# A change to a kernel

A Trainium2 kernel in raw Bass for eight cores. Each change is traced through the code before it is run; then its result is given, and at the end why.

## The inputs

From the reference program:

~~~python
kernel_name = 'mk_sandwich_d1_jaxref_1024_d296aa'
def setup_inputs(seed: int = 0):
    np.random.seed(seed)
    _w = jnp.asarray
    def _L0_attn_setup():
        import jax, jax.numpy as jnp
        import numpy as np
        D = 1024
        H = 16
        S = 2048
        B = 2
        LN_EPS = 1e-05
        key = jax.random.key(seed)
        ks = jax.random.split(key, 8)
        x = jax.random.normal(ks[0], (B, S, D), dtype=jnp.float32)
        W_w = jax.random.normal(ks[1], (3 * D, D), dtype=jnp.float32) * 0.02
        W_b = jnp.zeros((3 * D,), dtype=jnp.float32)
        proj_w = jax.random.normal(ks[2], (D, D), dtype=jnp.float32) * 0.02
        proj_b = jnp.zeros((D,), dtype=jnp.float32)
        ln_g = jnp.ones((D,), dtype=jnp.float32)
        ln_b = jnp.zeros((D,), dtype=jnp.float32)
        rpb = jax.random.normal(ks[3], (2 * S - 1, H), dtype=jnp.float32)
        return {'x': x, 'W_w': W_w, 'W_b': W_b, 'proj_w': proj_w, 'proj_b': proj_b, 'ln_g': ln_g, 'ln_b': ln_b, 'rpb': rpb}
    _L0_attn_in = _L0_attn_setup()
    def _L0_ffn_setup():
        import jax, jax.numpy as jnp
        import numpy as np
        HIDDEN = 1024
        INNER = 4096
        def _weight_quant(w):
            scale = 1.0 / jnp.clip(jnp.mean(jnp.abs(w)), 1e-05)
            wq = jnp.clip(jnp.round(w * scale), -1.0, 1.0) / scale
            return w + jax.lax.stop_gradient(wq - w)
        def _act_quant(x):
            scale = 127.0 / jnp.clip(jnp.max(jnp.abs(x), axis=-1, keepdims=True), 1e-05)
            xq = jnp.clip(jnp.round(x * scale), -128.0, 127.0) / scale
            return x + jax.lax.stop_gradient(xq - x)
        def _bitlinear(x, w):
            return jnp.einsum('bsi,oi->bso', _act_quant(x), _weight_quant(w))
        key = jax.random.key(seed)
        k0, k1, k2, k3 = jax.random.split(key, 4)
        x = jax.random.normal(k0, (4, 2048, HIDDEN), dtype=jnp.float32)
        w_gate = jax.random.normal(k1, (INNER, HIDDEN), dtype=jnp.float32) / np.sqrt(HIDDEN)
        w_up = jax.random.normal(k2, (INNER, HIDDEN), dtype=jnp.float32) / np.sqrt(HIDDEN)
        w_down = jax.random.normal(k3, (HIDDEN, INNER), dtype=jnp.float32) / np.sqrt(INNER)
        return {'x': x, 'w_gate': w_gate, 'w_up': w_up, 'w_down': w_down}
    _L0_ffn_in = _L0_ffn_setup()
    _d = {
        "L0_attn_x": _L0_attn_in["x"],
        "L0_attn_W_w": _L0_attn_in["W_w"],
        "L0_attn_W_b": _L0_attn_in["W_b"],
        "L0_attn_proj_w": _L0_attn_in["proj_w"],
        "L0_attn_proj_b": _L0_attn_in["proj_b"],
        "L0_attn_ln_g": _L0_attn_in["ln_g"],
        "L0_attn_ln_b": _L0_attn_in["ln_b"],
        "L0_attn_rpb": _L0_attn_in["rpb"],
        "L0_ffn_w_gate": _L0_ffn_in["w_gate"],
        "L0_ffn_w_up": _L0_ffn_in["w_up"],
        "L0_ffn_w_down": _L0_ffn_in["w_down"],
    }
    _x0 = _d["L0_attn_x"]
    _d["L0_attn_x"] = jax.random.normal(jax.random.fold_in(jax.random.key(seed), 1), (8, 2048, 1024), dtype=_x0.dtype)
    del _x0
    return _d
~~~

## The kernel

This version passes the check below. Parts that the changes do not touch are left out, as marked.

~~~python
import numpy as np
from contextlib import ExitStack
import concourse.bass as bass
import concourse.mybir as mybir
from concourse.ap import AP
from concourse.bass_utils import run_bass_kernel_spmd
from concourse.alu_op_type import AluOpType
F32 = mybir.dt.float32
BF16 = mybir.dt.bfloat16
F8 = mybir.dt.float8e4
I32 = mybir.dt.int32
AF = mybir.ActivationFunctionType
AX = mybir.AxisListType
OP = AluOpType
D = 1024
H = 16
INNER = 4096
S = 2048
NT = S // 128
# ... lines 20 to 25 stand in the diff
LAG = 2
def first_of_quarter(gg):
    return GROUPS[gg][2] == 0
# ... lines 29 to 32 left out
def end_of_quarter(q):
    return PER_PAIR * (q // 4) + (4, 12, 24, 40)[q % 4]
def columns(gg):
    _, qd, kt = GROUPS[gg]
    j = max(0, kt - 4 * qd)
    return 512 - 128 * j, 128 * j
# ... lines 39 to 44 stand in the diff
        order += [("q", 0, f), ("k", 0, f)]
# ... lines 46 to 56 stand in the diff
    return max(SMALL.index(("q", hp, qd)), SMALL.index(("k", hp, qd))) + 1
class Own:
    def __init__(self, sem):
        self.sem = sem
        self.n = 0
    def inc(self, ins):
        self.n += 1
        ins.then_inc(self.sem, 1)
    def wait(self, E):
        E.wait_ge(self.sem, self.n)
def build():
    nc = bass.Bass("TRN2", target_bir_lowering=False)
    def din(name, shape):
        return nc.dram_tensor(name, shape, F32, kind="ExternalInput").ap()
    x_in = din("x", [S, D])
# ... lines 72 to 76 left out
    projb_row = din("projb_row", [1, D])
    lng_row = din("lng_row", [1, D])
    lnb_row = din("lnb_row", [1, D])
    rpbmt = din("rpbmt", [H * R])
    wgT = din("wgT", [D, INNER])
    wuT = din("wuT", [D, INNER])
    wdT = din("wdT", [INNER, D])
    id_in = din("id_in", [128, 128])
    j_in = din("j_in", [128, 64])
    mask_in = din("mask_in", [128, 128])
# ... lines 87 to 93 stand in the diff
        def sem(nm):
            return st.enter_context(nc.semaphore(nm))
        def sems(nm, n):
            return [sem(nm + str(i)) for i in range(n)]
        v_own, a_own, p_own = sem("v_own"), sem("a_own"), sem("p_own")
        l_const, l_id, l_j, v_set, l_bv, l_rpb = (sem("l_const"), sem("l_id"), sem("l_j"), sem("v_set"), sem("l_bv"),
                                                  sem("l_rpb"))
        l_x, v_mvx, p_rsx, v_xn = sems("l_x", 4), sem("v_mvx"), sem("p_rsx"), sem("v_xn")
        t_xtr, a_xtr, l_wv, t_v, v_v = sem("t_xtr"), sem("a_xtr"), sem("l_wv"), sem("t_v"), sem("v_v")
        l_wqk, t_sm, a_sm = sems("l_wqk", 2), sem("t_sm"), sem("a_sm")
# ... lines 104 to 113 stand in the diff
                                                sem("a_xi"), sem("v_xq"))
        l_xt, l_gt = sem("l_xt"), sems("l_gt", 4)
        t_gu, a_silu, v_prod, v_sg, a_gi, v_gq = (sem("t_gu"), sem("a_silu"), sem("v_prod"), sem("v_sg"),
                                                  sem("a_gi"), sem("v_gq"))
        v_mvo, p_rso, a_o, p_fin, s_out = sem("v_mvo"), sem("p_rso"), sem("a_o"), sem("p_fin"), sem("s_out")
        place, offset = {}, {}
        def region(start, parts):
            for nm, shape, dt, size in parts:
                n = size * int(np.prod(shape[1:]))
                start = (start + 31) // 32 * 32
                place[nm] = nc.alloc_sbuf_tensor_at(nm, shape, dt, offset=start)
                offset[nm] = start
                start += n
# ... lines 127 to 133 stand in the diff
            ("mv1", [128, 2], F32, 4), ("rs1", [128, 1], F32, 4), ("mv2", [128, 2], F32, 4), ("rs2", [128, 1], F32, 4),
            ("mv3", [128, 2], F32, 4), ("rs3", [128, 1], F32, 4), ("c2", [128, NT], F32, 4), ("sx", [128, NT], F32, 4),
            ("rsg", [128, NT], F32, 4), ("rsu", [128, NT], F32, 4), ("mx", [128, 2, 4], F32, 4), ("mg", [128, 2], F32, 4),
            ("sg", [128, NT], F32, 4), ("rsd", [128, NT], F32, 4), ("mvo", [128, 2], F32, 4), ("rso", [128, 1], F32, 4),
            ("bo", [128, 1], F32, 4), ("to", [128, 1], F32, 4)])
# ... lines 139 to 144 stand in the diff
        e5 = region(e4, [("p_sb", [128, 3, 2, 512], BF16, 2), ("osb", [128, 512], F32, 4),
                         ("rec", [128, 512], F32, 4), ("wqk_bf", [128, 2, 2, 8, 128], BF16, 2), ("chunk", [128, 4, D], F32, 4),
# ... lines 147 to 162 stand in the diff
            "mv1", "rs1", "mv2", "rs2", "mv3", "rs3", "c2", "sx", "rsg", "rsu"))
        (mx, mg, sg, rsd, mvo, rso, bo, to) = (place[n] for n in ("mx", "mg", "sg", "rsd", "mvo", "rso", "bo", "to"))
        (oT, wproj_bf, wg_sb, x_sb, wv_bf, xn_fm, wu_sb, v_sb, k_sb, w2) = (place[n] for n in (
            "oT", "wproj_bf", "wg_sb", "x_sb", "wv_bf", "xn_fm", "wu_sb", "v_sb", "k_sb", "w2"))
        (p_sb, wqk_bf, osb, rec, chunk, c1, stage, xn_bf, bv_bc) = (place[n] for n in (
# ... lines 168 to 174 stand in the diff
            ps_v = [psum(m, f"ps_v{i}", [128, D]) for i in range(2)]
            ps_tr = [psum(m, f"ps_tr{i}", [128, D], BF16) for i in range(2)]
            ps_sm = [psum(m, f"ps_sm{i}", [128, 512]) for i in range(2)]
        with ExitStack() as m:
            ps_s = [psum(m, f"ps_s{i}", [128, 2, 512]) for i in range(2)]
            ps_o = psum(m, "ps_o", [128, 512])
            ps_den = psum(m, "ps_den", [128, 512])
        with ExitStack() as m:
# ... lines 183 to 190 stand in the diff
            return u - 128
        def row_block(mat, i):
            if mat == 2:
                return i * 128 * D, D
            return (i // 4) * 128 * INNER + (i % 4) * 1024, INNER
        def sync_program(E):
            for t in range(4):
                E.dma_start(out=x_sb[:, t, :], in_=x_in[t * 128:(t + 1) * 128, :]).then_inc(l_x[t], 16)
            E.dma_start(out=wb_sb[:], in_=wb_pc).then_inc(l_const, 16)
            E.dma_start(out=mask_sb[:], in_=mask_in).then_inc(l_const, 16)
            E.dma_start(out=bv_bc[:], in_=AP(wbv_row.tensor, 0, [[0, 128], [1, D]])).then_inc(l_bv, 16)
# ... lines 202 to 211 stand in the diff
                load_block(t - 4)
            def store_block(u):
                _, mat, i = unit(u)
                at, step = row_block(mat, i)
                k = staged(u)
# ... lines 217 to 253 stand in the diff
                E.dma_start(out=wd_sb[:, pi % 4, :, :],
                            in_=AP(wd_dram.tensor, (pi % 8) * 512 * D, [[D, 128], [128 * D, 4], [1, D]])
                            ).then_inc(l_wd[pi % 4], 16)
            def load_x(t):
                if t < NT:
                    E.wait_ge(v_x1, t)
                    E.dma_start(out=xr[:], in_=x_in[t * 128:(t + 1) * 128, :]).then_inc(l_xr, 16)
            def store_out(t):
                E.wait_ge(p_fin, t + 1)
                E.dma_start(out=out[t * 128:(t + 1) * 128, :], in_=ob[:]).then_inc(s_out, 16)
            def transpose_xq(t):
                E.wait_ge(v_xq, t + 1)
                if t >= 2:
                    E.wait_ge(t_gu, 8 * (t - 1))
                E.dma_start(out=xq_fm[:, t % 2, :, :], in_=xq_tm[:], transpose=True).then_inc(l_xt, 16)
            def transpose_gu(t, j):
                E.wait_ge(v_gq, 4 * t + j + 1)
# ... lines 271 to 280 stand in the diff
                transpose_gu(t - 1, 0)
                transpose_gu(t - 1, 1)
                if t >= 2:
# ... lines 284 to 296 left out
        def gpsimd_program(E):
# ... lines 298 to 306 left out
            def mask_bias(hp):
# ... lines 308 to 310 left out
                E.tensor_tensor(w2[:, hp % 2, 0:128], w2[:, hp % 2, 0:128], mask_sb[:], OP.add).then_inc(p_w2, 1)
            E.dma_start(out=id_bf[:], in_=id_in).then_inc(l_id, 16)
# ... lines 313 to 315 left out
            E.dma_start(out=j_bf[:], in_=j_in).then_inc(l_j, 16)
# ... lines 317 to 319 left out
            for t in range(NT):
                E.wait_ge(v_mvx, t + 1)
                own.inc(E.tensor_scalar(rsx[:, t:t + 1], mvx[:, t, 1:2], 1e-5, None, OP.add))
                own.wait(E)
                own.inc(E.tensor_tensor(rsx[:, t:t + 1], rsx[:, t:t + 1], neghalf[:], OP.pow))
                own.wait(E)
                own.inc(E.tensor_scalar(nbx[:, t:t + 1], mvx[:, t, 0:1], -1.0, None, OP.mult))
                own.wait(E)
                E.tensor_tensor(nbx[:, t:t + 1], nbx[:, t:t + 1], rsx[:, t:t + 1], OP.mult).then_inc(p_rsx, 1)
            def normalize(quarter):
                hp, qd = divmod(quarter, 4)
# ... lines 331 to 336 stand in the diff
            mask_bias(0)
            mask_bias(1)
            E.wait_ge(t_sm, small_done(0, 3))
            load_qk(2)
# ... lines 341 to 346 stand in the diff
                if hp + 2 < NP:
                    E.wait_ge(t_s, PER_PAIR * (hp + 1))
                    load_bias(hp + 2)
# ... lines 350 to 360 stand in the diff
                own.wait(E)
                own.inc(E.tensor_tensor(to[:], to[:], rsd[:, t:t + 1], OP.mult))
                own.wait(E)
                own.inc(E.tensor_scalar(to[:], to[:], 1e-5, None, OP.add))
                own.wait(E)
                own.inc(E.tensor_tensor(to[:], to[:], neghalf[:], OP.pow))
                own.wait(E)
                own.inc(E.tensor_tensor(rso[:], to[:], rsd[:, t:t + 1], OP.mult))
                own.wait(E)
                own.inc(E.tensor_tensor(to[:], mvo[:, 0:1], rso[:], OP.mult))
                own.wait(E)
                E.tensor_tensor(bo[:], c2[:, t:t + 1], to[:], OP.subtract).then_inc(p_rso, 1)
            def add_residual(t):
                E.wait_ge(a_o, t + 1)
# ... lines 375 to 385 stand in the diff
                if t + 1 < NT:
                    rstd(t + 1, mv1, rs1, v_mv1, p_rs1)
                    rstd(t + 1, mv2, rs2, v_mv2, p_rs2)
                    rstd(t + 1, mv3, rs3, v_mv3, p_rs3)
                    add_bias(t + 2)
        def tensor_program(E):
            E.wait_ge(l_id, 16)
            E.wait_ge(v_set, 1)
            def transpose_x(t):
                E.wait_ge(v_xn, t + 1)
                if t >= 2:
                    E.wait_ge(a_xtr, t - 1)
                for c in range(8):
                    mm = E.transpose(ps_tr[t % 2][:, c * 128:(c + 1) * 128], xn_bf[:, t % 2, c * 128:(c + 1) * 128], id_bf[:])
                mm.then_inc(t_xtr, 1)
            def values(t):
# ... lines 402 to 406 left out
                for kc in range(8):
                    for fh in range(2):
                        mm = E.matmul(ps_v[t % 2][:, fh * 512:(fh + 1) * 512], xn_fm[:, kc, t * 128:(t + 1) * 128],
                                      wv_bf[:, kc, fh * 512:(fh + 1) * 512], start=(kc == 0), stop=(kc == 7))
                mm.then_inc(t_v, 1)
            def small(n):
# ... lines 413 to 418 stand in the diff
                for kc in range(8):
                    mm = E.matmul(ps_sm[n % 2][:], wqk_bf[:, a % 2, "qk".index(kind), kc, :],
                                  xn_fm[:, kc, f * 512:(f + 1) * 512], start=(kc == 0), stop=(kc == 7))
                mm.then_inc(t_sm, 1)
# ... lines 423 to 433 left out
            def scores(gg):
                hp, qd, kt = GROUPS[gg]
# ... lines 436 to 442 left out
                if first_of_quarter(gg):
                    E.wait_ge(a_sm, small_done(hp, qd))
# ... lines 445 to 451 left out
                for s in range(2):
                    for c in range(2):
                        mm = E.matmul(ps_s[gg % 2][64 * c:64 * c + 64, s, 0:n], j_bf[64 * s:64 * s + 64, :],
                                      w2[64 * s:64 * s + 64, hp % 2, b0 + 64 - 64 * c:b0 + 64 - 64 * c + n],
                                      start=False, stop=True)
                mm.then_inc(t_s, 1)
            def weigh_values(gg):
                hp, qd, kt = GROUPS[gg]
# ... lines 460 to 462 left out
                if kt == 0:
                    if quarter == 0:
                        E.wait_ge(a_xtr, NT)
                    else:
                        E.wait_ge(a_ln, quarter)
                        E.wait_ge(a_osb, quarter)
                first, last = kt == 0, kt == 4 * qd + 3
                for s in range(2):
                    E.matmul(ps_o[64 * s:64 * s + 64, j:512], v_sb[:, kt, hp * 128 + 64 * s:hp * 128 + 64 * s + 64],
                             p_sb[:, gg % 3, s, 0:n], start=first, stop=last)
                for s in range(2):
# ... lines 474 to 479 stand in the diff
                    scores(gg)
# ... lines 481 to 495 stand in the diff
                    E.wait_ge(l_xt, 16 * (t + 1))
                if i >= 2:
                    E.wait_ge(a_silu, i - 1)
# ... lines 499 to 502 left out
                for kc in range(8):
                    mm = E.matmul(ps_u[k % 2][:], xq_fm[:, t % 2, kc, :], wu_sb[:, kc, k * 512:(k + 1) * 512],
                                  start=(kc == 0), stop=(kc == 7))
                mm.then_inc(t_gu, 1)
            def down(t, i):
# ... lines 508 to 512 left out
                for kc in range(4 * i, 4 * i + 4):
                    for fh in range(2):
                        mm = E.matmul(ps_dn[:, fh * 512:(fh + 1) * 512], gq_fm[:, kc, :],
# ... lines 516 to 542 stand in the diff
                E.bn_stats(st6[:, t % 2, 0:6], x_sb[:, t % 4, 0:512])
                own.inc(E.bn_stats(st6[:, t % 2, 6:12], x_sb[:, t % 4, 512:1024]))
                own.wait(E)
                E.bn_aggr(mvx[:, t, :], st6[:, t % 2, :]).then_inc(v_mvx, 1)
            def norm_x(t):
# ... lines 548 to 550 left out
                E.tensor_scalar(xn_bf[:, t % 2, :], x_sb[:, t % 4, :], mvx[:, t, 0:1], rsx[:, t:t + 1],
                                OP.subtract, OP.mult).then_inc(v_xn, 1)
            def keep_values(t):
                E.wait_ge(t_v, t + 1)
                if t == 0:
# ... lines 556 to 573 stand in the diff
                    E.tensor_reduce(wsum[:, mat:mat + 1], wacc[:, mat, :], AX.X, OP.add).then_inc(v_wsum, 1)
            def below(u):
                _, mat, i = unit(u)
# ... lines 577 to 598 stand in the diff
                    sum_block(u)
                    return
                below(u)
# ... lines 602 to 606 left out
            for t in range(NT):
# ... lines 608 to 610 left out
                if t == 0:
                    E.wait_ge(l_const, 32)
                    E.tensor_scalar(wbq_sb[:], wb_sb[:, 0:8], 1.0 / 32.0, None, OP.mult).then_inc(v_set, 1)
# ... lines 614 to 618 left out
                keep_values(t)
            for u in range(U_EARLY, NU):
                weight_unit(u)
# ... lines 622 to 630 stand in the diff
                own.wait(E)
                E.bn_aggr(mv[:], st6[:, 0, :]).then_inc(done, 1)
            def stats_y(t):
                E.wait_ge(v_y, 2 * t + 2)
                row_stats(yb, mv1, v_mv1)
            def norm_y(t):
                E.wait_ge(p_rs1, t + 1)
                own.inc(E.scalar_tensor_tensor(yb[:], yb[:], mv1[:, 0:1], g_bc[:], OP.subtract, OP.mult))
                own.wait(E)
                own.inc(E.scalar_tensor_tensor(yb[:], yb[:], rs1[:], b_bc[:], OP.mult, OP.add))
                own.wait(E)
# ... lines 642 to 648 stand in the diff
                E.scalar_tensor_tensor(x1b[:, t % 3, :], yb[:], rs2[:], xr[:], OP.mult, OP.add).then_inc(v_x1, 1)
                E.wait_ge(v_x1, t + 1)
                row_stats(x1b[:, t % 3, :], mv3, v_mv3)
            def scale_x1(t):
                s1 = sx[:, t:t + 1]
                E.wait_ge(p_rs3, t + 1)
                own.inc(E.tensor_scalar(yb[:], x1b[:, t % 3, :], mv3[:, 0:1], rs3[:], OP.subtract, OP.mult))
                own.wait(E)
                own.inc(E.reduce_max(s1, yb[:], axis=AX.X, apply_absolute_value=True))
                own.wait(E)
                own.inc(E.tensor_scalar(s1, s1, 1e-5, None, OP.max))
                own.wait(E)
                E.scalar_tensor_tensor(rsg[:, t:t + 1], s1, 1.0 / 127.0, mw[:, 0:1], OP.mult, OP.mult)
                own.inc(E.scalar_tensor_tensor(rsu[:, t:t + 1], s1, 1.0 / 127.0, mw[:, 1:2], OP.mult, OP.mult))
                own.wait(E)
                own.inc(E.reciprocal(s1, s1))
# ... lines 665 to 673 stand in the diff
                if t and k % 2 == 0:
                    E.wait_ge(v_gq, 4 * (t - 1) + k // 2 + 1)
                E.tensor_tensor(gu[:, k * 512:(k + 1) * 512], g_act[:, k % 2, :], ps_u[k % 2][:], OP.mult).then_inc(v_prod, 1)
# ... lines 677 to 681 left out
            def scale_gu(t):
                own.wait(E)
                own.inc(E.reduce_max(mg[:, 0:1], mx[:, t % 2, :], axis=AX.X))
                own.wait(E)
                own.inc(E.tensor_scalar(mg[:, 1:2], mg[:, 0:1], rsu[:, t:t + 1], 1e-5, OP.mult, OP.max))
                own.wait(E)
                E.scalar_tensor_tensor(rsd[:, t:t + 1], mg[:, 1:2], 1.0 / 127.0, mw[:, 2:3], OP.mult, OP.mult)
                own.inc(E.reciprocal(mg[:, 0:1], mg[:, 1:2]))
                own.wait(E)
                E.scalar_tensor_tensor(sg[:, t:t + 1], mg[:, 0:1], 127.0, rsu[:, t:t + 1], OP.mult, OP.mult).then_inc(v_sg, 1)
            def round_gu(t, j):
# ... lines 693 to 697 left out
                E.tensor_copy(gq_tm[:, j % 2, :], gu_i[:, j * 1024:(j + 1) * 1024]).then_inc(v_gq, 1)
            def stats_out(t):
                E.wait_ge(t_wd, 8 * t + 8)
# ... lines 701 to 714 stand in the diff
                    product(t, 0)
                if t >= 2:
# ... lines 717 to 755 left out
        def scalar_program(E):
            own = Own(a_own)
            def keep_small(n):
                kind, a, f = SMALL[n]
                E.wait_ge(t_sm, n + 1)
                cols = slice(f * 512, (f + 1) * 512)
# ... lines 762 to 767 stand in the diff
                    E.activation(k_sb[:, a % 2, cols], ps_sm[n % 2][:], AF.Identity, bias=wb_sb[:, 8 + a:9 + a], scale=1.0
                                 ).then_inc(a_sm, 1)
            for t in range(NT):
                E.wait_ge(t_xtr, t + 1)
                E.activation(xn_fm[:, :, t * 128:(t + 1) * 128], ps_tr[t % 2][:].rearrange("p (a b) -> p a b", a=8),
                             AF.Identity, scale=1.0).then_inc(a_xtr, 1)
# ... lines 774 to 780 left out
            def exp_scores(gg):
                n, _ = columns(gg)
                E.wait_ge(t_s, gg + 1)
                if gg >= 3:
                    E.wait_ge(t_pv, gg - 2)
                E.activation(p_sb[:, gg % 3, :, 0:n], ps_s[gg % 2][:, :, 0:n], AF.Exp, scale=1.0).then_inc(a_exp, 1)
            def take_output(quarter):
                E.wait_ge(t_pv, end_of_quarter(quarter))
                if quarter:
                    E.wait_ge(p_o, quarter)
                E.activation(rec[:], ps_den[:], AF.Ln, scale=1.0).then_inc(a_ln, 1)
# ... lines 792 to 810 stand in the diff
                E.activation(yb_i[:], yb[:], AF.Identity, scale=sx[:, t:t + 1]).then_inc(a_xi, 1)
            def silu(t, k):
# ... lines 813 to 816 left out
                E.activation(g_act[:, k % 2, :], ps_g[k % 2][:], AF.Silu, scale=rsg[:, t:t + 1]).then_inc(a_silu, 1)
            def integers_gu(t, j):
                if j == 0:
                    E.wait_ge(v_sg, t + 1)
                cols = slice(j * 1024, (j + 1) * 1024)
                E.activation(gu_i[:, cols], gu[:, cols], AF.Identity, scale=sg[:, t:t + 1]).then_inc(a_gi, 1)
            def scale_out(t):
                E.wait_ge(p_rso, t + 1)
# ... lines 825 to 833 stand in the diff
                if t >= 2:
                    scale_out(t - 2)
# ... lines 836 to 909 left out
~~~

## The check

Each version is built for the chip and then run in the instruction-level simulator with its race detector on. The run must end, and the outputs must be finite and agree with the reference within bounds. A version can fail by a data race, a semaphore race, a deadlock, NaN or inf, wrong values, a read of memory that it has not written, or a refusal by the build. The simulator fills memory that was never written with NaN and refuses most reads of bytes that still belong to an earlier tile.

## Change 1, to the kernel above

~~~diff
--- before.py
+++ after.py
@@ -20,6 +20,7 @@
 NP = H // 2
 R = 2 * S - 1
 NEG = -1.0e30
+MAGIC = 12582912.0
 GROUPS = [(hp, qd, kt) for hp in range(NP) for qd in range(4) for kt in range(4 * qd + 4)]
 NG = len(GROUPS)
 PER_PAIR = NG // NP
@@ -39,6 +40,20 @@
 UNITS = [("sum", 0), ("sum", 1), ("sum", 2), ("quant", 0), ("quant", 1), ("quant", 2)]
 NU = 32 * len(UNITS)
 U_EARLY = 10
+def block_slots():
+    order = list(range(4, 12)) + list(range(4))
+    slots = [u % 4 if u < 14 or u >= 96 else order[(u - 14) % 12] for u in range(NU)]
+    before, turn, last, count = [], [], {}, {}
+    for u, k in enumerate(slots):
+        before.append(last.get(k))
+        count[k] = count.get(k, 0) + 1
+        turn.append(count[k])
+        last[k] = u
+    return slots, before, turn
+SLOT, BEFORE, TURN = block_slots()
+MEAN_AT = (112, 165, 218)
+FIRST_PROJ = PER_PAIR * (NP - 1) + 11
+UP_AT = PER_PAIR * (NP - 1) + 6
 def small_uses():
     order, at = [], {}
     for f in range(4):
@@ -46,11 +61,14 @@
     for gg in range(NG):
         hp, qd, kt = GROUPS[gg]
         if hp + 1 < NP and kt == 2 * qd + 1:
-            at[gg] = len(order)
+            at.setdefault(gg, []).append(len(order))
             order.append(("k", hp + 1, qd))
         if hp + 1 < NP and last_of_quarter(gg):
-            at[gg] = len(order)
+            at.setdefault(gg, []).append(len(order))
             order.append(("q", hp + 1, qd))
+        if gg in MEAN_AT:
+            at.setdefault(gg, []).append(len(order))
+            order.append(("mean", MEAN_AT.index(gg), 0))
     return order, at
 SMALL, SMALL_AT = small_uses()
 def small_done(hp, qd):
@@ -87,7 +105,6 @@
     out = nc.dram_tensor("out", [S, D], F32, kind="ExternalOutput").ap()
     rpb_dram = nc.dram_tensor("rpb_bf", [H * R], BF16, kind="Internal").ap()
     wu_dram = nc.dram_tensor("wu_q", [D, INNER], F8, kind="Internal").ap()
-    mean_dram = nc.dram_tensor("mean_w", [3, 128], F32, kind="Internal").ap()
     wd_dram = nc.dram_tensor("wd_q", [INNER, D], F8, kind="Internal").ap()
     st = ExitStack()
     with st:
@@ -104,10 +121,10 @@
         l_w2, p_w2 = sems("l_w2", 2), sem("p_w2")
         t_s, a_exp, t_pv, a_ln, a_rec, a_osb, p_o = (sem("t_s"), sem("a_exp"), sem("t_pv"), sem("a_ln"),
                                                      sem("a_rec"), sem("a_osb"), sem("p_o"))
-        l_ch, v_wu, v_c1, s_st = sems("l_ch", 4), sem("v_wu"), sem("v_c1"), sems("s_st", 4)
-        v_wsum, s_mean, l_mean, v_mean = sem("v_wsum"), sem("s_mean"), sem("l_mean"), sem("v_mean")
+        l_ch, v_wu, v_c1, s_st = sems("l_ch", 12), sem("v_wu"), sem("v_c1"), sems("s_st", 4)
+        v_wsum, v_mean = sem("v_wsum"), sem("v_mean")
         l_wp, l_wu, l_wd, t_wd = sem("l_wp"), sem("l_wu"), sems("l_wd", 4), sem("t_wd")
-        l_bc, l_xr, a_xpb, p_xpb = sem("l_bc"), sem("l_xr"), sem("a_xpb"), sem("p_xpb")
+        l_bc, l_first, l_xr, a_xpb, p_xpb = sem("l_bc"), sem("l_first"), sem("l_xr"), sem("a_xpb"), sem("p_xpb")
         t_pj, v_y, v_mv1, p_rs1, v_mv2, p_rs2 = (sem("t_pj"), sem("v_y"), sem("v_mv1"), sem("p_rs1"),
                                                  sem("v_mv2"), sem("p_rs2"))
         v_x1, v_mv3, p_rs3, v_sx, a_xi, v_xq = (sem("v_x1"), sem("v_mv3"), sem("p_rs3"), sem("v_sx"),
@@ -127,7 +144,7 @@
             return start
         e0 = region(16512, [
             ("id_bf", [128, 128], BF16, 2), ("j_bf", [128, 64], BF16, 2), ("ones_bf", [128, 64], BF16, 2),
-            ("wrow", [128, 3, 128], F32, 4), ("wb_sb", [128, 24], F32, 4), ("wbq_sb", [128, 8], F32, 4),
+            ("ones_f", [128, 128], F32, 4), ("wb_sb", [128, 24], F32, 4), ("wbq_sb", [128, 8], F32, 4),
             ("neghalf", [128, 1], F32, 4), ("mvx", [128, NT, 2], F32, 4), ("rsx", [128, NT], F32, 4),
             ("nbx", [128, NT], F32, 4), ("st6", [128, 2, 12], F32, 4), ("wacc", [128, 3, 32], F32, 4),
             ("wsum", [128, 3], F32, 4), ("mw", [128, 3], F32, 4), ("th", [128, 3], F32, 4), ("nth", [128, 3], F32, 4),
@@ -139,6 +156,7 @@
         e1 = region(e0, [("oT", [128, NP, S], BF16, 2), ("wproj_bf", [128, 8, D], BF16, 2)])
         e2 = region(e1, [("wg_sb", [128, 8, INNER], F8, 1)])
         region(e1, [("x_sb", [128, 4, D], F32, 4), ("wv_bf", [128, 8, D], BF16, 2)])
+        region(e1, [("chunk_more", [128, 8, D], F32, 4)])
         e3 = region(e2, [("xn_fm", [128, 8, S], BF16, 2)])
         region(e2, [("wu_sb", [128, 8, INNER], F8, 1)])
         e4 = region(e3, [("v_sb", [128, NT, D], BF16, 2), ("k_sb", [128, 2, S], BF16, 2), ("w2", [128, 2, S + 64], BF16, 2)])
@@ -147,16 +165,19 @@
                          ("c1", [128, 2, D], BF16, 2), ("stage", [128, 4, D], F8, 1)])
         region(e4, [("xn_bf", [128, 2, D], BF16, 2), ("bv_bc", [128, D], F32, 4)])
         e6 = region(e5, [("mask_sb", [128, 128], F32, 4)])
-        e7 = region(e3, [("wd_sb", [128, 4, 4, D], F8, 1), ("xr", [128, D], F32, 4), ("yb", [128, D], F32, 4),
-                         ("x1b", [128, 3, D], F32, 4), ("xq_tm", [128, D], BF16, 2), ("xq_fm", [128, 2, 8, 128], BF16, 2),
-                         ("gu", [128, INNER], F32, 4), ("g_act", [128, 2, 512], BF16, 2), ("gq_tm", [128, 2, D], BF16, 2),
-                         ("gq_fm", [128, 32, 128], BF16, 2), ("ob", [128, D], F32, 4),
-                         ("g_bc", [128, D], F32, 4), ("b_bc", [128, D], F32, 4), ("pb_bc", [128, D], F32, 4)])
-        assert max(e6, e7) <= 229344, (e6, e7)
+        region(offset["v_sb"], [("wd_sb", [128, 4, 4, D], F8, 1), ("gu", [128, INNER], F32, 4)])
+        region(offset["k_sb"], [("xr", [128, D], F32, 4), ("gq_tm", [128, 2, D], BF16, 2)])
+        region(offset["w2"], [("pb_bc", [128, D], F32, 4)])
+        region(offset["w2"] + 2 * (S + 64), [("ob", [128, D], F32, 4)])
+        region(offset["p_sb"], [("gq_fm", [128, 32, 128], BF16, 2)])
+        region(offset["wqk_bf"], [("g_bc", [128, D], F32, 4), ("b_bc", [128, D], F32, 4)])
+        region(offset["chunk"], [("yb", [128, D], F32, 4), ("x1b", [128, 3, D], F32, 4)])
+        region(offset["c1"], [("xq_tm", [128, D], BF16, 2), ("xq_fm", [128, 2, 8, 128], BF16, 2), ("g_act", [128, 2, 512], BF16, 2)])
+        assert e6 <= 229344 and 4 * (S + 64) <= offset["p_sb"] - offset["w2"], e6
         region(offset["yb"], [("yb_i", [128, D], I32, 4)])
         region(offset["gu"], [("gu_i", [128, INNER], I32, 4)])
-        (id_bf, j_bf, ones_bf, wrow, wb_sb, wbq_sb, neghalf, mask_sb) = (place[n] for n in (
-            "id_bf", "j_bf", "ones_bf", "wrow", "wb_sb", "wbq_sb", "neghalf", "mask_sb"))
+        (id_bf, j_bf, ones_bf, ones_f, wb_sb, wbq_sb, neghalf, mask_sb) = (place[n] for n in (
+            "id_bf", "j_bf", "ones_bf", "ones_f", "wb_sb", "wbq_sb", "neghalf", "mask_sb"))
         (mvx, rsx, nbx, st6, wacc, wsum, mw, th, nth) = (place[n] for n in (
             "mvx", "rsx", "nbx", "st6", "wacc", "wsum", "mw", "th", "nth"))
         (mv1, rs1, mv2, rs2, mv3, rs3, c2, sx, rsg, rsu) = (place[n] for n in (
@@ -168,7 +189,8 @@
             "p_sb", "wqk_bf", "osb", "rec", "chunk", "c1", "stage", "xn_bf", "bv_bc"))
         (wd_sb, xr, yb, x1b, xq_tm, xq_fm, gu, g_act, gq_tm, gq_fm, ob) = (place[n] for n in (
             "wd_sb", "xr", "yb", "x1b", "xq_tm", "xq_fm", "gu", "g_act", "gq_tm", "gq_fm", "ob"))
-        (g_bc, b_bc, pb_bc, yb_i, gu_i) = (place[n] for n in ("g_bc", "b_bc", "pb_bc", "yb_i", "gu_i"))
+        (g_bc, b_bc, pb_bc, yb_i, gu_i, chunk_more) = (place[n] for n in (
+            "g_bc", "b_bc", "pb_bc", "yb_i", "gu_i", "chunk_more"))
         def psum(stack, nm, shape, dt=F32):
             return stack.enter_context(nc.psum_tensor(nm, shape, dt))
         with ExitStack() as m:
@@ -183,8 +205,10 @@
             ps_g = [psum(m, f"ps_g{i}", [128, 512]) for i in range(2)]
             ps_u = [psum(m, f"ps_u{i}", [128, 512]) for i in range(2)]
             ps_dn = psum(m, "ps_dn", [128, D])
-            ps_pj = psum(m, "ps_pj", [128, 512])
+            ps_pj = [psum(m, f"ps_pj{i}", [128, 512]) for i in range(2)]
         NSMALL = len(SMALL)
+        def held(u):
+            return chunk[:, SLOT[u], :] if SLOT[u] < 4 else chunk_more[:, SLOT[u] - 4, :]
         def unit(u):
             return UNITS[u // 32] + (u % 32,)
         def staged(u):
@@ -202,10 +226,13 @@
             def load_block(u):
                 _, mat, i = unit(u)
                 at, step = row_block(mat, i)
-                if u >= 4:
-                    E.wait_ge(v_wu, u - 3)
-                E.dma_start(out=chunk[:, u % 4, :], in_=AP((wgT, wuT, wdT)[mat].tensor, at, [[step, 128], [1, 1024]])
-                            ).then_inc(l_ch[u % 4], 16)
+                if BEFORE[u] is not None:
+                    E.wait_ge(v_wu, BEFORE[u] + 1)
+                elif u >= 4:
+                    E.wait_ge(v_xn, NT)
+                    E.wait_ge(t_v, NT)
+                E.dma_start(out=held(u), in_=AP((wgT, wuT, wdT)[mat].tensor, at, [[step, 128], [1, 1024]])
+                            ).then_inc(l_ch[SLOT[u]], 16)
             for t in range(4, NT):
                 E.wait_ge(v_xn, t - 3)
                 E.dma_start(out=x_sb[:, t % 4, :], in_=x_in[t * 128:(t + 1) * 128, :]).then_inc(l_x[t % 4], 16)
@@ -217,37 +244,12 @@
                 E.wait_ge(v_wu, u + 1)
                 E.dma_start(out=AP((None, wu_dram, wd_dram)[mat].tensor, at, [[step, 128], [1, 1024]]),
                             in_=stage[:, k % 4, :]).then_inc(s_st[k % 4], 16)
-            def store_sum(mat):
-                E.wait_ge(v_wsum, mat + 1)
-                E.dma_start(out=AP(mean_dram.tensor, mat * 128, [[1, 128], [1, 1]]), in_=wsum[:, mat:mat + 1]).then_inc(s_mean, 16)
-            def load_sums(mat):
-                E.wait_ge(s_mean, 16 * (mat + 1))
-                E.dma_start(out=wrow[:, mat, :], in_=AP(mean_dram.tensor, mat * 128, [[0, 128], [1, 128]])).then_inc(l_mean, 16)
             for u in range(NT - 4, NU):
                 load_block(u)
                 if u - 4 >= 128:
                     store_block(u - 4)
-                if u in (36, 68, 100):
-                    store_sum((u - 36) // 32)
-                if u in (40, 72, 104):
-                    load_sums((u - 40) // 32)
             for u in range(NU - 4, NU):
                 store_block(u)
-            E.wait_ge(t_sm, NSMALL)
-            for i in range(4):
-                E.wait_ge(s_st[i], 16 * 8)
-            for i in range(2):
-                E.dma_start(out=wu_sb[:, 4 * i:4 * i + 4, :],
-                            in_=AP(wu_dram.tensor, i * 512 * INNER, [[INNER, 128], [128 * INNER, 4], [1, INNER]])
-                            ).then_inc(l_wu, 16)
-            E.wait_ge(t_pv, NG)
-            E.wait_ge(p_o, 4 * NP)
-            for i in range(4):
-                E.wait_ge(s_st[i], 16 * 16)
-            E.dma_start(out=xr[:], in_=x_in[0:128, :]).then_inc(l_xr, 16)
-            E.dma_start(out=pb_bc[:], in_=AP(projb_row.tensor, 0, [[0, 128], [1, D]])).then_inc(l_bc, 16)
-            E.dma_start(out=g_bc[:], in_=AP(lng_row.tensor, 0, [[0, 128], [1, D]])).then_inc(l_bc, 16)
-            E.dma_start(out=b_bc[:], in_=AP(lnb_row.tensor, 0, [[0, 128], [1, D]])).then_inc(l_bc, 16)
             def load_down(pi):
                 if pi >= 4:
                     E.wait_ge(t_wd, pi - 3)
@@ -271,10 +273,14 @@
                 if t:
                     E.wait_ge(t_wd, 8 * (t - 1) + 2 * j + 2)
                 E.dma_start(out=gq_fm[:, 8 * j:8 * j + 8, :], in_=gq_tm[:, j % 2, :], transpose=True).then_inc(l_gt[j], 16)
+            load_x(1)
+            transpose_xq(0)
+            E.wait_ge(t_pv, NG)
+            E.wait_ge(p_o, 4 * NP)
+            for i in range(4):
+                E.wait_ge(s_st[i], 16 * 16)
             for pi in range(4):
                 load_down(pi)
-            load_x(1)
-            transpose_xq(0)
             load_x(2)
             transpose_xq(1)
             for t in range(1, NT + 1):
@@ -331,6 +337,11 @@
                 E.wait_ge(a_osb, quarter + 1)
                 E.wait_ge(a_rec, quarter + 1)
                 E.tensor_tensor(oT[:, hp, qd * 512:(qd + 1) * 512], osb[:], rec[:], OP.mult).then_inc(p_o, 1)
+            def rstd(n, mv, rs, got, done):
+                E.wait_ge(got, n + 1)
+                own.inc(E.tensor_scalar(rs[:], mv[:, 1:2], 1e-5, None, OP.add))
+                own.wait(E)
+                E.tensor_tensor(rs[:], rs[:], neghalf[:], OP.pow).then_inc(done, 1)
             E.wait_ge(l_rpb, 16)
             load_bias(0)
             load_bias(1)
@@ -341,6 +352,11 @@
             E.dma_start(out=wproj_bf[:], in_=AP(wprojT.tensor, 0, [[D, 128], [128 * D, 8], [1, D]])).then_inc(l_wp, 16)
             for hp in range(NP):
                 for qd in range(4):
+                    if 4 * hp + qd == 4 * NP - 2:
+                        rstd(0, mv1, rs1, v_mv1, p_rs1)
+                        rstd(0, mv2, rs2, v_mv2, p_rs2)
+                    if 4 * hp + qd == 4 * NP - 1:
+                        rstd(0, mv3, rs3, v_mv3, p_rs3)
                     normalize(4 * hp + qd)
                     if qd == 1 and hp >= 1 and hp + 1 < NP:
                         mask_bias(hp + 1)
@@ -350,11 +366,13 @@
                 if hp + 3 < NP:
                     E.wait_ge(t_sm, small_done(hp + 1, 3))
                     load_qk(hp + 3)
-            def rstd(n, mv, rs, got, done):
-                E.wait_ge(got, n + 1)
-                own.inc(E.tensor_scalar(rs[:], mv[:, 1:2], 1e-5, None, OP.add))
-                own.wait(E)
-                E.tensor_tensor(rs[:], rs[:], neghalf[:], OP.pow).then_inc(done, 1)
+                if hp == NP - 2:
+                    E.wait_ge(t_sm, NSMALL)
+                    E.wait_ge(t_s, PER_PAIR * (NP - 1))
+                    E.dma_start(out=xr[:], in_=x_in[0:128, :]).then_inc(l_first, 16)
+                    E.dma_start(out=pb_bc[:], in_=AP(projb_row.tensor, 0, [[0, 128], [1, D]])).then_inc(l_bc, 16)
+                    E.dma_start(out=g_bc[:], in_=AP(lng_row.tensor, 0, [[0, 128], [1, D]])).then_inc(l_bc, 16)
+                    E.dma_start(out=b_bc[:], in_=AP(lnb_row.tensor, 0, [[0, 128], [1, D]])).then_inc(l_bc, 16)
             def rstd_out(t):
                 E.wait_ge(v_mvo, t + 1)
                 own.inc(E.tensor_tensor(to[:], mvo[:, 1:2], rsd[:, t:t + 1], OP.mult))
@@ -375,11 +393,10 @@
                 E.tensor_tensor(ob[:], ob[:], x1b[:, t % 3, :], OP.add).then_inc(p_fin, 1)
             def add_bias(t):
                 if t < NT:
-                    E.wait_ge(a_xpb, t + 1)
+                    E.wait_ge(a_xpb, t)
                     E.tensor_tensor(yb[:], yb[:], pb_bc[:], OP.add).then_inc(p_xpb, 1)
-            E.wait_ge(l_bc, 48)
-            add_bias(0)
-            for t in range(-1, NT + 2):
+            add_bias(1)
+            for t in range(NT + 2):
                 if t >= 2:
                     rstd_out(t - 2)
                     add_residual(t - 2)
@@ -413,6 +430,10 @@
                 kind, a, f = SMALL[n]
                 if n >= 2:
                     E.wait_ge(a_sm, n - 1)
+                if kind == "mean":
+                    E.wait_ge(v_wsum, a + 1)
+                    E.matmul(ps_sm[n % 2][:, 0:1], ones_f[:], wsum[:, a:a + 1], start=True, stop=True).then_inc(t_sm, 1)
+                    return
                 if a == 0:
                     E.wait_ge(a_xtr, 4 * f + 4)
                 E.wait_ge(l_wqk[a % 2], 16 * (a // 2 + 1))
@@ -474,6 +495,14 @@
                     mm = E.matmul(ps_den[64 * s:64 * s + 64, j:512], ones_bf[:], p_sb[:, gg % 3, s, 0:n],
                                   start=first, stop=last)
                 mm.then_inc(t_pv, 1)
+            def project(t, fh):
+                i = 2 * t + fh
+                if i >= 2:
+                    E.wait_ge(v_y, i - 1)
+                for hp in range(NP):
+                    mm = E.matmul(ps_pj[fh][:], oT[:, hp, t * 128:(t + 1) * 128], wproj_bf[:, hp, fh * 512:(fh + 1) * 512],
+                                  start=(hp == 0), stop=(hp == NP - 1))
+                mm.then_inc(t_pj, 1)
             E.wait_ge(l_j, 16)
             for gg in range(NG + LAG):
                 if gg < NG:
@@ -481,15 +510,14 @@
                 if gg >= LAG:
                     weigh_values(gg - LAG)
                     if gg - LAG in SMALL_AT:
-                        small(SMALL_AT[gg - LAG])
-            def project(t, fh):
-                i = 2 * t + fh
-                if i:
-                    E.wait_ge(v_y, i)
-                for hp in range(NP):
-                    mm = E.matmul(ps_pj[:], oT[:, hp, t * 128:(t + 1) * 128], wproj_bf[:, hp, fh * 512:(fh + 1) * 512],
-                                  start=(hp == 0), stop=(hp == NP - 1))
-                mm.then_inc(t_pj, 1)
+                        for n in SMALL_AT[gg - LAG]:
+                            small(n)
+                    if gg - LAG == FIRST_PROJ:
+                        E.wait_ge(l_wp, 16)
+                        E.wait_ge(p_o, 4 * NP - 3)
+                        E.wait_ge(a_sm, NSMALL)
+                        project(0, 0)
+                        project(0, 1)
             def gate_up(t, k):
                 i = 8 * t + k
                 if k == 0:
@@ -516,27 +544,26 @@
                                       wd_sb[:, pi % 4, kc - 4 * i, fh * 512:(fh + 1) * 512],
                                       start=(kc == 0), stop=(kc == 31))
                 mm.then_inc(t_wd, 1)
-            E.wait_ge(l_wp, 16)
-            E.wait_ge(p_o, 4 * NP)
-            E.wait_ge(a_sm, NSMALL)
-            project(0, 0)
-            project(0, 1)
             E.wait_ge(l_wu, 32)
-            E.wait_ge(v_wu, NU)
+            E.wait_ge(v_wu, 128)
             E.wait_ge(a_exp, NG)
-            E.wait_ge(a_ln, 4 * NP)
-            E.wait_ge(a_osb, 4 * NP)
             for t in range(NT + 1):
                 for k in range(8):
                     if t < NT:
                         gate_up(t, k)
                     if k < 2 and t + 1 < NT:
+                        if t == 0 and k == 0:
+                            E.wait_ge(p_o, 4 * NP)
                         project(t + 1, k)
+                    if t == 1 and k == 1:
+                        E.wait_ge(a_ln, 4 * NP)
+                        E.wait_ge(a_osb, 4 * NP)
                     if t and k >= 2:
                         for i in ((0,), (1,), (2,), (3,), (4, 5), (6, 7))[k - 2]:
                             down(t - 1, i)
         def vector_program(E):
             own = Own(v_own)
+            E.memset(ones_f[:], 1.0)
             E.memset(ones_bf[:], 1.0).then_inc(v_set, 1)
             def stats_x(t):
                 E.wait_ge(l_x[t % 4], 16 * (t // 4 + 1))
@@ -556,18 +583,16 @@
                     E.wait_ge(l_bv, 16)
                 E.tensor_tensor(v_sb[:, t, :], ps_v[t % 2][:], bv_bc[:], OP.add).then_inc(v_v, 1)
             def mean_of(mat):
-                E.wait_ge(l_mean, 16 * (mat + 1))
-                own.inc(E.tensor_reduce(mw[:, mat:mat + 1], wrow[:, mat, :], AX.X, OP.add))
-                own.wait(E)
-                own.inc(E.tensor_scalar(mw[:, mat:mat + 1], mw[:, mat:mat + 1], 1.0 / float(D * INNER), 1e-5, OP.mult, OP.max))
+                E.wait_ge(a_sm, SMALL.index(("mean", mat, 0)) + 1)
+                own.inc(E.tensor_scalar(mw[:, mat:mat + 1], mw[:, mat:mat + 1], 1e-5, None, OP.max))
                 own.wait(E)
                 E.tensor_scalar(th[:, mat:mat + 1], mw[:, mat:mat + 1], 0.5, None, OP.mult)
                 E.tensor_scalar(nth[:, mat:mat + 1], mw[:, mat:mat + 1], -0.5, None, OP.mult).then_inc(v_mean, 1)
                 E.wait_ge(v_mean, mat + 1)
             def sum_block(u):
                 _, mat, i = unit(u)
-                E.wait_ge(l_ch[u % 4], 16 * (u // 4 + 1))
-                E.tensor_reduce(wacc[:, mat, i:i + 1], chunk[:, u % 4, :], AX.X, OP.add,
+                E.wait_ge(l_ch[SLOT[u]], 16 * TURN[u])
+                E.tensor_reduce(wacc[:, mat, i:i + 1], held(u), AX.X, OP.add,
                                 apply_absolute_value=True).then_inc(v_wu, 1)
                 if i == 31:
                     E.wait_ge(v_wu, u + 1)
@@ -577,22 +602,24 @@
                 k = u - 96
                 if i == 0:
                     mean_of(mat)
-                E.wait_ge(l_ch[u % 4], 16 * (u // 4 + 1))
+                E.wait_ge(l_ch[SLOT[u]], 16 * TURN[u])
                 if k >= 2:
                     E.wait_ge(v_wu, u - 1)
-                E.tensor_scalar(c1[:, k % 2, :], chunk[:, u % 4, :], nth[:, mat:mat + 1], None, OP.is_lt).then_inc(v_c1, 1)
+                E.tensor_scalar(c1[:, k % 2, :], held(u), nth[:, mat:mat + 1], None, OP.is_lt).then_inc(v_c1, 1)
             def ternary(u):
                 _, mat, i = unit(u)
                 k = u - 96
                 E.wait_ge(v_c1, k + 1)
                 if mat == 0:
+                    if i == 0:
+                        E.wait_ge(v_wu, 96)
                     dst = wg_sb[:, i // 4, (i % 4) * 1024:(i % 4) * 1024 + 1024]
                 else:
                     j = staged(u)
                     dst = stage[:, j % 4, :]
                     if j >= 4:
                         E.wait_ge(s_st[j % 4], 16 * (j // 4))
-                E.scalar_tensor_tensor(dst, chunk[:, u % 4, :], th[:, mat:mat + 1], c1[:, k % 2, :], OP.is_gt, OP.subtract,
+                E.scalar_tensor_tensor(dst, held(u), th[:, mat:mat + 1], c1[:, k % 2, :], OP.is_gt, OP.subtract,
                                        saturate=False).then_inc(v_wu, 1)
             def weight_unit(u):
                 if u < 96:
@@ -622,9 +649,9 @@
             def add_proj(t, fh):
                 cols = slice(fh * 512, (fh + 1) * 512)
                 E.wait_ge(t_pj, 2 * t + fh + 1)
-                if fh == 0:
-                    E.wait_ge(p_xpb, t + 1)
-                E.tensor_tensor(yb[:, cols], ps_pj[:], yb[:, cols], OP.add).then_inc(v_y, 1)
+                if t and fh == 0:
+                    E.wait_ge(p_xpb, t)
+                E.tensor_tensor(yb[:, cols], ps_pj[fh][:], yb[:, cols], OP.add).then_inc(v_y, 1)
             def row_stats(of, mv, done):
                 E.bn_stats(st6[:, 0, 0:6], of[:, 0:512])
                 own.inc(E.bn_stats(st6[:, 0, 6:12], of[:, 512:1024]))
@@ -642,7 +669,8 @@
                 row_stats(yb, mv2, v_mv2)
             def residual(t):
                 E.wait_ge(p_rs2, t + 1)
-                E.wait_ge(l_xr, 16 * (t + 1))
+                if t:
+                    E.wait_ge(l_xr, 16 * t)
                 if t >= 3:
                     E.wait_ge(p_fin, t - 2)
                 E.scalar_tensor_tensor(c2[:, t:t + 1], mv2[:, 0:1], -1.0, rs2[:], OP.mult, OP.mult)
@@ -665,9 +693,8 @@
                 own.wait(E)
                 E.tensor_scalar(s1, s1, 127.0, None, OP.mult).then_inc(v_sx, 1)
             def round_x1(t):
-                E.wait_ge(a_xi, t + 1)
-                if t:
-                    E.wait_ge(l_xt, 16 * t)
+                E.wait_ge(a_xi, t)
+                E.wait_ge(l_xt, 16 * t)
                 E.tensor_copy(xq_tm[:], yb_i[:]).then_inc(v_xq, 1)
             def product(t, k):
                 E.wait_ge(a_silu, 8 * t + k + 1)
@@ -701,14 +728,23 @@
                 if t:
                     E.wait_ge(p_rso, t)
                 row_stats(ps_dn, mvo, v_mvo)
+            E.wait_ge(l_first, 16)
             E.wait_ge(l_bc, 48)
+            E.wait_ge(v_wu, NU)
+            own.inc(E.tensor_scalar(yb[:], xr[:], rsx[:, 0:1], nbx[:, 0:1], OP.mult, OP.add))
+            own.wait(E)
+            own.inc(E.tensor_tensor(yb[:], yb[:], pb_bc[:], OP.add))
+            own.wait(E)
             add_proj(0, 0)
             add_proj(0, 1)
             stats_y(0)
             norm_y(0)
             residual(0)
             scale_x1(0)
-            round_x1(0)
+            E.wait_ge(v_sx, 1)
+            own.inc(E.tensor_scalar(yb[:], yb[:], sx[:, 0:1], MAGIC, OP.mult, OP.add))
+            own.wait(E)
+            E.tensor_scalar(xq_tm[:], yb[:], MAGIC, None, OP.subtract).then_inc(v_xq, 1)
             for t in range(NT + 2):
                 nxt = t + 1 < NT
                 if t < NT:
@@ -762,6 +798,8 @@
                 if kind == "q":
                     E.activation(oT[:, a, cols], ps_sm[n % 2][:], AF.Identity, bias=wbq_sb[:, a:a + 1], scale=1.0 / 32.0
                                  ).then_inc(a_sm, 1)
+                elif kind == "mean":
+                    E.activation(mw[:, a:a + 1], ps_sm[n % 2][:, 0:1], AF.Identity, scale=1.0 / float(D * INNER)).then_inc(a_sm, 1)
                 elif kind == "k":
                     if a >= 2:
                         E.wait_ge(t_s, PER_PAIR * (a - 1))
@@ -792,19 +830,29 @@
                 E.activation(osb[:], ps_o[:], AF.Identity, scale=1.0).then_inc(a_osb, 1)
                 E.wait_ge(a_ln, quarter + 1)
                 E.activation(rec[:], rec[:], AF.Exp, scale=-1.0).then_inc(a_rec, 1)
+            def load_up():
+                E.wait_ge(t_sm, NSMALL)
+                for i in range(4):
+                    E.wait_ge(s_st[i], 16 * 8)
+                for i in range(2):
+                    E.dma_start(out=wu_sb[:, 4 * i:4 * i + 4, :].bitcast(BF16),
+                                in_=AP(wu_dram.tensor, i * 512 * INNER, [[INNER, 128], [128 * INNER, 4], [1, INNER]]).bitcast(BF16)
+                                ).then_inc(l_wu, 16)
             for gg in range(NG + LAG):
                 if gg < NG:
                     exp_scores(gg)
                 if gg >= LAG and last_of_quarter(gg - LAG):
                     take_output(quarter_of(gg - LAG))
                 if gg >= LAG and gg - LAG in SMALL_AT:
-                    keep_small(SMALL_AT[gg - LAG])
+                    for n in SMALL_AT[gg - LAG]:
+                        keep_small(n)
+                if gg == UP_AT:
+                    load_up()
             def norm_of_x(t):
                 if t >= NT:
                     return
-                E.wait_ge(l_xr, 16 * (t + 1))
-                if t:
-                    E.wait_ge(v_xq, t)
+                E.wait_ge(l_xr, 16 * t)
+                E.wait_ge(v_xq, t)
                 E.activation(yb[:], xr[:], AF.Identity, bias=nbx[:, t:t + 1], scale=rsx[:, t:t + 1]).then_inc(a_xpb, 1)
             def integers_x(t):
                 E.wait_ge(v_sx, t + 1)
@@ -825,9 +873,9 @@
                 if t:
                     E.wait_ge(s_out, 16 * t)
                 E.activation(ob[:], ps_dn[:], AF.Identity, bias=bo[:], scale=rso[:]).then_inc(a_o, 1)
-            norm_of_x(0)
-            integers_x(0)
             norm_of_x(1)
+            for i in range(4):
+                E.wait_ge(s_st[i], 16 * 16)
             for t in range(NT + 2):
                 if t < NT:
                     silu(t, 0)
~~~

### Trace

**Step 1, hunks in order.**
- `MAGIC`, `block_slots`, `MEAN_AT`, `FIRST_PROJ`, `UP_AT`: 12 chunk slots and trigger points.
- `small_uses`: lists per `gg`, plus three "mean" entries.
- `mean_dram`, `s_mean`, `l_mean` go; `l_ch` grows to 12; `l_first` is new.
- `wrow` becomes `ones_f`; `chunk_more` lies at `e1`; the second-phase buffers lie on attention buffers.
- `ps_pj` gets two banks.
- Sync: slot-aware loads; the `wu_sb`, `xr` and bias loads leave; a late wait group precedes `load_down`.
- GpSimd: `rstd(0, ...)` inside attention, first loads after pair 6, `add_bias` from 1.
- Tensor: mean matmul, `project(0, .)` at `FIRST_PROJ`, waits moved.
- Vector: `ones_f` memset, new mean, tile 0 computed by Vector.
- Scalar: mean evacuation, `load_up`, tile 0 calls dropped.

**Step 2, chunk slots.** Units 0..13 use `u % 4`; 14..21 use slots 4..11, 22..25 use 0..3, then the cycle repeats; from 96 it is `u % 4`. Unit 22 has BEFORE 12, turn 5. Unit 95 has slot 1; unit 96 takes slot 0, last used by 94, so it waits `v_wu` 95. Each load waits for the slot's previous reader, so one DMA per `l_ch` semaphore is in flight, and `16 * TURN[u]` counts exactly. Could the first use of slots 4..11 hit `x_sb` or `wv_bf`? `E.wait_ge(v_xn, NT)` and `E.wait_ge(t_v, NT)` cover both, and all x loads and units 0..13 are issued earlier on that queue. Could `wg_sb` be written over an unread `chunk_more`? `E.wait_ge(v_wu, 96)` precedes the first ternary write. Sizes: 8*4096 = 32768 bytes for each of `chunk_more`, `wg_sb` and `x_sb` + `wv_bf`.

**Step 3, means.** PER_PAIR is 40 and NG 320. Groups 112, 165 and 218 have (qd, kt) = (3,8), (1,1), (2,6); none coincides with a k or q entry. `small` waits `v_wsum` a+1; the sums for all matrices need only loads and the end of the value phase, so no cycle through attention appears. Mean 0 is needed by unit 96, after the sums. Tensor and Scalar walk SMALL in one order, so `a_sm` at index+1 names that evacuation. `ones_f` is memset before the `ones_bf` memset carrying `v_set`; the Trainium skill's TensorE page says Vector's queue is strict FIFO, and the increment follows the later instruction. fp32 operands of 128x128 and 128x1 write one column of a bank; reuse of that bank is held by `a_sm` n-1. The result is the partition total, scaled by 1/(D*INNER), then clamped at 1e-5 as before.

**Step 4, overlays in bytes.** `v_sb` 32768 = `wd_sb` 16384 + `gu` 16384. `k_sb` 8192 = `xr` 4096 + `gq_tm` 4096. Each `w2` half is 4224, above 4096. `gq_fm` 8192 = `p_sb` 6144 + `osb` 2048. `wqk_bf` 8192 = `g_bc` + `b_bc`. `chunk` 16384 = `yb` 4096 + `x1b` 12288. `c1` + `stage` 8192 = 2048 + 4096 + 2048. The assertion compares 8448 with 8448. `e6` shrinks by 1024 from `ones_f`, so the limit is not endangered.

**Step 5, lifetimes of the early loads.** `xr` lies on `k_sb` slot 0 and `pb_bc` on `w2` slot 0, both last read by pair 6. The GpSimd waits `t_s` 280, which ends pair 6 scores; pair 7 uses slot 1. `g_bc` and `b_bc` need the last q/k matmul: `t_sm` NSMALL. Does GpSimd stall there? The last small is at group 279, Tensor iteration 281; the bias for pair 7 was masked at hp 6, qd 1, and normalize(27) is already past. No loop.

**Step 6, the remaining overlays.** `yb`, `x1b` and `xq_tm` are first written by Vector after `E.wait_ge(v_wu, NU)`. `xq_fm[:, 0]` lies on `c1[1]`, dead by `v_xq` 1. `xq_fm[:, 1]` lies on stage slots 0 and 1: transpose_xq(1) comes after `s_st` 256 on every slot. `g_act` lies on stage 2 and 3: Scalar waits the same counts before its loop. `wd_sb` and `gq_fm` follow `t_pv` NG and `p_o` 32. `gu` is first written after `a_silu` 1, which follows a gate_up issued behind every weigh_values on Tensor. `ob` follows `p_rso`, much later.

**Step 7, the mid-attention projection as a possible deadlock.** FIRST_PROJ is 291, the last group of pair 7, qd 1. `p_o` 29 means quarters 0..28, exactly what columns 0..127 of `oT` need. GpSimd stops before normalize(30) for `v_mv1`; Vector supplies it after `l_first`, `l_bc`, `v_wu` NU and `t_pj` 2. NU needs sync loads and stores and mean 2 (group 218), none behind quarter 30. Scalar's `load_up` at 286 needs `s_st` 128, supplied by Vector and sync from matrix 1. Scalar's take_output(31) waits `p_o` 31, after the two rstd calls; Vector does not need that output. `rstd(0, mv3)` before normalize(31) needs residual(0), which needs only `p_rs2`. The circle does not close.

**Step 8, PSUM.** Banks: `ps_pj` 6 and 7 lie on `ps_sm`, guarded by `a_sm` NSMALL. `ps_g`/`ps_u` 0..3 lie on `ps_s`, guarded by `a_exp` NG. `ps_dn` 4 and 5 lie on `ps_o`/`ps_den`; the first `down` is at t=1, k=2, after the `a_ln` and `a_osb` waits at k=1. Project i reuses the bank of i-2 and waits `v_y` i-1: correct.

**Step 9, shifted counts.** `l_xr`, `a_xpb`, `p_xpb` and `a_xi` all start at tile 1: load_x(1) gives `l_xr` 16, norm_of_x(1) waits 16, add_bias(1) waits `a_xpb` 1, add_proj(1) waits `p_xpb` 1, round_x1(1) waits `a_xi` 1. The removed GpSimd `l_bc` wait is carried by `l_bc` → Vector → `v_xq` 1 → norm_of_x(1) → `a_xpb` 1. Tile 0 uses `rsx`, `nbx` already finished before `v_xn`; rounding by 1.5*2^23 gives integers to ±127, exact in bf16. norm_of_x(1) overwrites `yb` only after `v_xq` 1.

**Step 10, `load_up`.** `wu_sb` lies on `xn_fm`, whose last reader is under `t_sm` NSMALL; the DRAM bytes are under `s_st` 128. Both sides are bitcast to BF16, with 4096-byte contiguous rows, so the byte counts agree and no cast results. The Trainium skill does not say how `bitcast` rescales a DRAM offset; a plain reinterpretation halves steps and offset on contiguous even rows. Tensor's gate_up waits `l_wu` 32 and `v_wu` 128.

**Step 11, forecast.** No certain fault was found. Remaining doubts are the bitcast form and lines left out. The riskiest new access is the write of `xr`/`pb_bc` over `k_sb`/`w2` during pair 7, closed by `E.wait_ge(t_s, PER_PAIR * (NP - 1))`. The version is expected to pass.

Verdict before the run: it passes the check (chance of passing: 79 in 100).

### Result

The version passed the check. It also gave the right result on a Trainium2 chip.

## Why change 1 passed

A near version read memory that it had not written, or went out of bounds:

~~~text
RuntimeError: Attempt to read data for sbuf tensor stage_pairs_96 (id: 59) accessed memory that's potentially conflicting with
  - stage_95 (line 141, 
~~~

From that version to this one (the hunks that bear on the fault; one other is left out):

~~~diff
--- before.py
+++ after.py
@@ -160,10 +160,8 @@
         e3 = region(e2, [("xn_fm", [128, 8, S], BF16, 2)])
         region(e2, [("wu_sb", [128, 8, INNER], F8, 1)])
-        region(e2, [("wu_pairs", [128, 8, INNER // 2], BF16, 2)])
         e4 = region(e3, [("v_sb", [128, NT, D], BF16, 2), ("k_sb", [128, 2, S], BF16, 2), ("w2", [128, 2, S + 64], BF16, 2)])
         e5 = region(e4, [("p_sb", [128, 3, 2, 512], BF16, 2), ("osb", [128, 512], F32, 4),
                          ("rec", [128, 512], F32, 4), ("wqk_bf", [128, 2, 2, 8, 128], BF16, 2), ("chunk", [128, 4, D], F32, 4),
                          ("c1", [128, 2, D], BF16, 2), ("stage", [128, 4, D], F8, 1)])
-        region(offset["stage"], [("stage_pairs", [128, 4, D // 2], BF16, 2)])
         region(e4, [("xn_bf", [128, 2, D], BF16, 2), ("bv_bc", [128, D], F32, 4)])
         e6 = region(e5, [("mask_sb", [128, 128], F32, 4)])
@@ -192,6 +190,6 @@
         (wd_sb, xr, yb, x1b, xq_tm, xq_fm, gu, g_act, gq_tm, gq_fm, ob) = (place[n] for n in (
             "wd_sb", "xr", "yb", "x1b", "xq_tm", "xq_fm", "gu", "g_act", "gq_tm", "gq_fm", "ob"))
-        (g_bc, b_bc, pb_bc, yb_i, gu_i, chunk_more, wu_pairs, stage_pairs) = (place[n] for n in (
-            "g_bc", "b_bc", "pb_bc", "yb_i", "gu_i", "chunk_more", "wu_pairs", "stage_pairs"))
+        (g_bc, b_bc, pb_bc, yb_i, gu_i, chunk_more) = (place[n] for n in (
+            "g_bc", "b_bc", "pb_bc", "yb_i", "gu_i", "chunk_more"))
         def psum(stack, nm, shape, dt=F32):
             return stack.enter_context(nc.psum_tensor(nm, shape, dt))
@@ -245,9 +243,6 @@
                 k = staged(u)
                 E.wait_ge(v_wu, u + 1)
-                if mat == 1:
-                    to, held_as = AP(wu_dram.tensor, at // 2, [[step // 2, 128], [1, 512]]), stage_pairs
-                else:
-                    to, held_as = AP(wd_dram.tensor, at, [[step, 128], [1, 1024]]), stage
-                E.dma_start(out=to, in_=held_as[:, k % 4, :]).then_inc(s_st[k % 4], 16)
+                E.dma_start(out=AP((None, wu_dram, wd_dram)[mat].tensor, at, [[step, 128], [1, 1024]]),
+                            in_=stage[:, k % 4, :]).then_inc(s_st[k % 4], 16)
             for u in range(NT - 4, NU):
                 load_block(u)
@@ -841,7 +836,7 @@
                     E.wait_ge(s_st[i], 16 * 8)
                 for i in range(2):
-                    E.dma_start(out=wu_pairs[:, 4 * i:4 * i + 4, :],
-                                in_=AP(wu_dram.tensor, i * 512 * INNER // 2,
-                                       [[INNER // 2, 128], [128 * INNER // 2, 4], [1, INNER // 2]])).then_inc(l_wu, 16)
+                    E.dma_start(out=wu_sb[:, 4 * i:4 * i + 4, :].bitcast(BF16),
+                                in_=AP(wu_dram.tensor, i * 512 * INNER, [[INNER, 128], [128 * INNER, 4], [1, INNER]]).bitcast(BF16)
+                                ).then_inc(l_wu, 16)
             for gg in range(NG + LAG):
                 if gg < NG:
~~~

The change loads the stored fp8 weights through a two-byte view, so the easiest break is reading bytes under a name that did not write them. `E.dma_start(out=wu_sb[:, 4 * i:4 * i + 4, :].bitcast(BF16),` keeps the tensor `wu_sb`: the DMA writes it and `gate_up` reads it under that name. The store likewise reads `stage[:, k % 4, :]`, the tensor that `ternary` wrote.

The near version declared a second tensor over the same bytes, `region(offset["stage"], [("stage_pairs", ...` , and stored from `held_as = ... stage_pairs`. Vector still wrote `stage`. The message says so: `stage_pairs_96` "accessed memory that's potentially conflicting with" `stage_95`. The refused access is likely the first matrix 1 store, unit 128. The rule, from the check's text and the message: for most reads, bytes must be read through the tensor that holds them. `wu_pairs`, loaded by DMA while the matmul reads `wu_sb`, likely breaks it too (not run).

The other overlays, such as `yb` on `chunk`, are written under their new name before being read, and the order comes from waits such as `E.wait_ge(v_wu, NU)`. The near version on a chip: not run.

The trace in hindsight. The forecast was right. Steps 5 to 7 decided it, with the lifetimes of the early loads and the absence of a circle at `FIRST_PROJ`; step 10 examined the view that the near version shows to matter. The trace did not ask there why one tensor under a bitcast differs from two overlapping tensors, and it named the `xr`/`pb_bc` write as riskiest. Recounted and holding: unit 22 (BEFORE 12, turn 5), 8448 bytes against 8448, `t_s` 280, `p_o` 29, `s_st` 128 and 256. Step 9's claim that `rsx` and `nbx` finish before `v_xn` rests on left-out lines of `norm_x`. The result settles the doubt over how `bitcast` rescales the DRAM pattern.

To carry over. When a change moves data as another dtype, check that writer and reader name the same tensor, viewed by `bitcast`. Most reads of a second tensor placed over the same bytes are refused by the simulator when they come before it is written under its own name.
